# A change to a kernel

A Trainium2 kernel in raw Bass. Each change is traced through the code before it is run; then its result is given, and at the end why.

## The inputs

The reference program's inputs, by name, type and shape:

~~~text
x: float32 [4, 256, 128]
ctx_1024: float32 [4, 512, 128]
mask_BxS2_bk0: bool [4, 512]
mask_BxSxS2_bk1: bool [4, 256, 512]
L0_xattn_Wq: float32 [128, 128]
L0_xattn_bq: float32 [128]
L0_xattn_Wkv: float32 [256, 128]
L0_xattn_bkv: float32 [256]
L0_xattn_qn_w: float32 [8]
L0_xattn_qn_b: float32 [8]
L0_xattn_kn_w: float32 [8]
L0_xattn_kn_b: float32 [8]
L0_xattn_Wo: float32 [128, 128]
L0_xattn_bo: float32 [128]
L0_ffn_Wq: float32 [128, 128]
L0_ffn_bq: float32 [128]
L0_ffn_Wk: float32 [128, 128]
L0_ffn_bk: float32 [128]
L0_ffn_Wv: float32 [128, 128]
L0_ffn_bv: float32 [128]
L0_ffn_Wo: float32 [128, 128]
L0_ffn_bo: float32 [128]
L0_ffn_gW: float32 [128, 8]
L0_ffn_gb: float32 [8]
L0_ffn_W1: float32 [8, 128, 256]
L0_ffn_b1: float32 [8, 256]
L0_ffn_W2: float32 [8, 256, 128]
L0_ffn_b2: float32 [8, 128]
L0_ffn_ln1_g: float32 [128]
L0_ffn_ln1_b: float32 [128]
L0_ffn_ln2_g: float32 [128]
L0_ffn_ln2_b: float32 [128]
L1_xattn_Wq: float32 [128, 16, 8]
L1_xattn_bq: float32 [16, 8]
L1_xattn_Wk: float32 [128, 16, 8]
L1_xattn_bk: float32 [16, 8]
L1_xattn_Wv: float32 [128, 16, 8]
L1_xattn_bv: float32 [16, 8]
L1_xattn_Wo: float32 [16, 8, 128]
L1_xattn_bo: float32 [128]
L1_ffn_w_router: float32 [128, 8]
L1_ffn_b_router: float32 [8]
L1_ffn_w1: float32 [8, 128, 512]
L1_ffn_b1: float32 [8, 512]
L1_ffn_w2: float32 [8, 512, 128]
L1_ffn_b2: float32 [8, 128]
~~~

## The kernel

This version passes the check below. Parts that the changes do not touch are left out, as marked.

~~~python
import concourse.bass as bass
from concourse import mybir
from contextlib import ExitStack
F32 = mybir.dt.float32
BF16 = mybir.dt.bfloat16
U8 = mybir.dt.uint8
U32 = mybir.dt.uint32
ALU = mybir.AluOpType
ACT = mybir.ActivationFunctionType
AX = mybir.AxisListType
P = 128
B, SQ, SK, D = 4, 256, 512, 128
H, DH = 16, 8
TOK = B * SQ
NT = TOK // P
HU = 4
UPB = H // HU
UNITS = B * UPB
QT = SQ // P
E = 8
CH = 512
QPART = (0, 0, 0, 1, 1, 2)
KPART = (0, 1, 2, 0, 1, 0)
K_RUNS = ((0, 3), (3, 2), (5, 1))
ROW_MASK, ROW_MAX = 64, 96
KROWS = ROW_MAX + 1
VW = 32
MASKED = -(2.0 ** 99)
LOWEST = -3.0e38
ISQ = DH ** -0.5
class Phase:
    def __init__(self, name, nk, sem, qk_norm, mask):
        self.name, self.nk, self.qk_norm, self.mask = name, nk, qk_norm, mask
        self.kw = nk * P
        kc = B * self.kw // CH
        jobs = []
        for c in range(kc):
            jobs.append(("k", c))
            if c < TOK // CH:
                jobs.append(("q", c))
        self.jobs = jobs
        self.vt = B * nk
        s = lambda what: sem(f"{name}_{what}")
        self.w_loaded = s("w_loaded")
        self.proj_ready = s("proj_ready")
        self.u_ready = qk_norm and s("u_ready")
        self.cent_ready = qk_norm and s("cent_ready")
        self.sq_ready = qk_norm and s("sq_ready")
        self.var_ready = qk_norm and s("var_ready")
        self.sd_ready = qk_norm and s("sd_ready")
        self.full_ready = s("full_ready")
        self.hi_ready = s("hi_ready")
        self.rest_ready = s("rest_ready")
        self.mid_ready = s("mid_ready")
        self.parts_ready = s("parts_ready")
        self.kept = [s(f"kept{r}") for r in range(2)]
        self.placed = s("placed")
        self.maskrow_placed = mask != "full" and s("maskrow_placed")
        self.v_ps = s("v_ps")
        self.v_ready = s("v_ready")
        self.v_masked = mask == "key" and s("v_masked")
        self.vcur_ready = s("vcur_ready")
        self.max_ps = s("max_ps")
        self.max_done = s("max_done")
        self.max_row = s("max_row")
        self.max_placed = [s(f"max_placed{r}") for r in range(2)]
        self.st_ps = s("st_ps")
        self.exp_done = s("exp_done")
        self.pv_done = s("pv_done")
        self.o_ready = s("o_ready")
        self.ot_ps = s("ot_ps")
        self.rd_ready = s("rd_ready")
        self.norm_done = s("norm_done")
        self.att_ps = s("att_ps")
        self.att_ready = s("att_ready")
        self.out_ps = s("out_ps")
        self.out_done = s("out_done")
def batches(a, j):
    kind, c = a.jobs[j]
    w = a.kw if kind == "k" else SQ
    return range(c * CH // w, (c + 1) * CH // w), w
def kept_total(a, j):
    return sum(16 * len(batches(a, i)[0]) for i in range(j % 2, j + 1, 2))
def placed_total(a):
    return sum(16 * len(batches(a, j)[0]) * len(K_RUNS if a.jobs[j][0] == "k" else QPART)
               for j in range(len(a.jobs)))
class NormSemaphores:
    def __init__(self, sem):
        self.var_ready = sem("norm_var_ready")
        self.sd_ready = sem("norm_sd_ready")
        self.done = sem("norm_done")
        self.t_ps = sem("norm_t_ps")
        self.t_ready = sem("norm_t_ready")
class Norm:
    def __init__(self, i, halves_before, tiles_before, shared):
        self.i, self.half0, self.tile0 = i, halves_before, tiles_before
        self.var_ready, self.sd_ready, self.done = shared.var_ready, shared.sd_ready, shared.done
        self.t_ps, self.t_ready = shared.t_ps, shared.t_ready
class GateSemaphores:
    def __init__(self, sem):
        self.logit_ps = sem("gate_logit_ps")
        self.shifted = sem("gate_shifted")
        self.gate_exp = sem("gate_exp")
        self.weight_ready = sem("gate_weight_ready")
        self.wt_ps = sem("gate_wt_ps")
        self.wt_ready = sem("gate_wt_ready")
        self.b2_ps = sem("gate_b2_ps")
        self.acc_ready = sem("gate_acc_ready")
class Moe:
    def __init__(self, i, ft, sem, gates, act, topk):
        self.i, self.ft, self.act, self.topk, self.gates = i, ft, act, topk, gates
        s = lambda what: sem(f"moe{i}_{what}")
        self.small_loaded = s("small_loaded")
        self.w_loaded = [s(f"w_loaded{r}") for r in range(2)]
        self.up_ps = s("up_ps")
        self.hid_ready = s("hid_ready")
        self.down_ps = s("down_ps")
        self.down_done = s("down_done")
def build(nc, I, out):
    ctx = ExitStack()
    with ctx:
        sb = lambda name, shape, dt=F32: ctx.enter_context(nc.sbuf_tensor(name, shape, dt))
        sem = lambda name: ctx.enter_context(nc.semaphore(name))
        PS = ctx.enter_context(nc.psum_tensor("PS", [P, 8, CH], F32))
        Kop = sb("Kop", [P, B * H, SK], BF16)
        Qop = sb("Qop", [P, B * H, SQ], BF16)
        Kself = Kop[:].rearrange("p a (c k) -> p (a c) k", k=SQ)[:, 0:B * H, :]
        scratch = sb("scratch", [P, 16 * CH])
        X = sb("X", [P, NT, D])
        XN = sb("XN", [P, NT, D])
        XB = sb("XB", [P, NT, D])
# ... lines 132 to 134 left out
        parts = sb("parts", [P, 2, 3, CH], BF16)
        Vall = sb("Vall", [P, B * H, 4, DH + 1])
        Vcur = sb("Vcur", [P, 2, 4, HU, VW])
        mqk = sb("mqk", [P, B * QT, SK], BF16)
        mkq = sb("mkq", [P, B * 2, 2 * SQ], BF16)
        osb = sb("osb", [P, 2, SQ])
        mst = sb("mst", [P, 2, 32], BF16)
        mtr = sb("mtr", [P, 2, 32], BF16)
        ident = sb("ident", [P, P])
        identb = sb("identb", [P, P], BF16)
# ... lines 145 to 165 left out
        W = {}
# ... lines 167 to 184 left out
        prob = scratch[:].rearrange("p (r c) -> p r c", r=2)
# ... lines 186 to 190 left out
        pool_rows = sem("pool_rows")
# ... lines 192 to 198 left out
        A = [Phase("ax", 4, sem, True, "key"), Phase("as", 2, sem, False, None),
# ... lines 200 to 203 left out
        N = [Norm(i, 2 * (i - (i > 3)), NT * i + (i > 2), norms) for i in range(6)]
        gate_sems = GateSemaphores(sem)
        M = [Moe(0, 2, sem, gate_sems, ACT.Relu, 2), Moe(1, 4, sem, gate_sems, ACT.Gelu, 1)]
        identb_ready = sem("identb_ready")
        mqk_ready = sem("mqk_ready")
        bcast = lambda ap, n: ap.partition_broadcast(n)
        kept_q = nc.dram_tensor("kept_q", (B, 3 * DH, H, SQ), BF16, kind="Internal").ap()
        kept_k = {nk: nc.dram_tensor(f"kept_k{nk}", (B, 3 * DH, H, nk * P), BF16, kind="Internal").ap()
# ... lines 212 to 214 left out
        def _(sp):
# ... lines 216 to 236 left out
            def place_parts(a):
                def place(j):
                    sp.wait_ge(a.kept[j % 2], kept_total(a, j))
                    k = a.jobs[j][0] == "k"
                    op = (Kop if a.nk == 4 else Kself) if k else Qop
                    back = (kept_k[a.nk] if k else kept_q)
                    for b in batches(a, j)[0]:
                        for first, n in (K_RUNS if k else [(t, 1) for t in range(len(QPART))]):
                            part = (KPART if k else QPART)[first]
                            sp.dma_start(op[first * DH:(first + n) * DH, b * H:(b + 1) * H, :],
                                         back[b, part * DH:(part + n) * DH, :, :]).then_inc(a.placed, 16)
                for j, (kind, c) in enumerate(a.jobs):
# ... lines 249 to 251 left out
                    for i, b in enumerate(bs):
                        sp.dma_start(back[b].rearrange("(s d) h t -> (d h) s t", s=3),
                                     parts[:, j % 2, :, i * w:(i + 1) * w]).then_inc(a.kept[j % 2], 16)
                    if j:
                        place(j - 1)
                place(len(a.jobs) - 1)
            def place_max(a, u, par, half):
                sp.wait_ge(a.max_row, u + 1)
                for g in range(4):
                    dst = Qop[ROW_MAX:ROW_MAX + 1, bass.ds(u * HU, HU), :].rearrange(
                        "o h (q g j) -> o (h q) g j", q=QT, g=4)[:, :, g, :]
                    sp.dma_start(dst, mtr[32 * g:32 * g + HU * QT, par, :]).then_inc(a.max_placed[par], 16)
            def attention(a):
                if a.mask == "key":
                    sp.wait_ge(maskrow_ready, 1)
                    for h in range(H):
                        sp.dma_start(
                            Kop[ROW_MASK:ROW_MASK + 1, :, :].rearrange("o (b h) k -> o b h k", h=H)[:, :, h, :],
                            maskrow.rearrange("o (b k) -> o b k", b=B)).then_inc(a.maskrow_placed, 16)
                place_parts(a)
                place_max(a, 0, 0, 0)
                place_max(a, 1, 1, 0)
                with sp.Fori(1, UNITS // 2) as k:
                    place_max(a, 2 * k, 0, k)
                    place_max(a, 2 * k + 1, 1, k)
            def experts(i, m):
                def load(e, slot, name):
                    w = m.ft * P
                    sp.dma_start(w1s[:, slot, 0:w + m.ft], I[f"w1{i}"][bass.ds(e, 1), :, :].rearrange("e p f -> p (e f)")).then_inc(m.w_loaded[slot], 16)
                    sp.dma_start(w2s[:, slot, 0:w], I[f"w2{i}"][bass.ds(e, 1), :, :].rearrange("e p f -> p (e f)")).then_inc(m.w_loaded[slot], 16)
                load(0, 0, "")
                load(1, 1, "")
                with sp.Fori(1, E // 2) as k:
                    sp.wait_ge(m.down_ps, (2 * k - 1) * NT)
                    load(2 * k, 0, "")
                    sp.wait_ge(m.down_ps, 2 * k * NT)
                    load(2 * k + 1, 1, "")
            attention(A[0])
            sp.wait_ge(A[0].pv_done, UNITS)
            sp.dma_start(mkq_raw, I["mask1_kq"]).then_inc(masks_loaded, 16)
            sp.wait_ge(zerorow_ready, 1)
            for h in range(H):
                sp.dma_start(
                    Kop[ROW_MASK:ROW_MASK + 1, :, :].rearrange("o (b h) k -> o b h k", h=H)[:, :, h, :],
                    zrow.rearrange("o (b k) -> o b k", b=B)).then_inc(A[1].maskrow_placed, 16)
            attention(A[1])
            sp.wait_ge(A[1].pv_done, UNITS)
            experts(0, M[0])
            sp.wait_ge(M[0].down_ps, E * NT)
            attention(A[2])
            sp.wait_ge(A[2].pv_done, UNITS)
            experts(1, M[1])
            sp.wait_ge(M[1].down_done, E * NT)
            sp.dma_start(out.rearrange("(t p) d -> p t d", p=P), XB[:]).then_inc(stored, 16)
            sp.wait_ge(stored, 16)
        @block.gpsimd
        def _(pool):
            nc.gpsimd.memset(Qop[32:64, :, :].bitcast(F32), 0.0).then_inc(pool_rows, 1)
            pool.wait_ge(pool_rows, 1)
            nc.gpsimd.memset(Qop[64:96, :, :], 1.0).then_inc(pool_rows, 1)
            pool.wait_ge(pool_rows, 2)
            nc.gpsimd.memset(Kop[96:128, 0:32, :], -1.0).then_inc(pool_rows, 1)
            pool.wait_ge(pool_rows, 3)
            nc.gpsimd.memset(Vcur[:], 0.0)
            nc.gpsimd.memset(mst[:], 0.0)
            nc.gpsimd.memset(eps6[:], 1e-6)
            nc.gpsimd.memset(zrow, 0.0).then_inc(zerorow_ready, 1)
            for e in range(E):
                nc.gpsimd.memset(iota[:, e:e + 1], float(e))
            nc.gpsimd.memset(Vall[:], 1.0).then_inc(pool_const, 1)
            pool.wait_ge(masks_loaded, 16 * 3)
            nc.gpsimd.tensor_scalar(mqk[:], mraw, MASKED, None,
                                    ALU.mult).then_inc(mqk_ready, 1)
            def stage(a, u, par, first=False):
                if not first:
                    pool.wait_ge(a.pv_done, u - 1)
                src = Vall[:, bass.ds(u * HU, HU), 0:a.nk, :].rearrange("p h k d -> p k h d")
                last = nc.gpsimd.tensor_copy(Vcur[:, par, 0:a.nk, :, 0:DH + 1], src)
                last.then_inc(a.vcur_ready, 1)
            for a in A:
                if a.mask == "key":
                    pool.wait_ge(a.v_ready, a.vt)
                    pool.wait_ge(dve_const, 1)
                    for t in range(a.vt):
                        b, k = divmod(t, a.nk)
                        v = Vall[:, b * H:(b + 1) * H, k, :]
                        nc.gpsimd.tensor_scalar(v, v, keep[:, t:t + 1], None, ALU.mult).then_inc(a.v_masked, 1)
                    pool.wait_ge(a.v_masked, a.vt)
                else:
                    pool.wait_ge(a.v_ready, a.vt)
                stage(a, 0, 0, True)
                stage(a, 1, 1, True)
                with pool.Fori(1, UNITS // 2) as k:
                    stage(a, 2 * k, 0)
                    stage(a, 2 * k + 1, 1)
                if a.mask == "key":
                    pool.wait_ge(a.vcur_ready, UNITS)
                    nc.gpsimd.memset(Vall[:], 1.0).then_inc(pool_const, 1)
        @block.scalar
        def _(act):
            def norm_sd(n):
                act.wait_ge(n.var_ready, n.i + 1)
                nc.scalar.activation(sd[:], veps[:], ACT.Sqrt).then_inc(n.sd_ready, 1)
            def norm_transposed(n):
                for half in range(2):
                    act.wait_ge(n.t_ps, n.half0 + half + 1)
                    nc.scalar.copy(xT[:, half * CH:(half + 1) * CH], PS[:, 6 + half, :]).then_inc(n.t_ready, 1)
            def prepare(a):
                nj = len(a.jobs)
                if a.qk_norm:
                    act.wait_ge(pool_const, 1)
                    for j in range(nj):
                        act.wait_ge(a.cent_ready, j + 1)
                        nc.scalar.copy(cbuf[:, j, :], PS[:, j, :])
                        nc.scalar.activation(ubuf[:, j, :], PS[:, j, :], ACT.Square).then_inc(a.sq_ready, 1)
                    for j in range(nj):
                        act.wait_ge(a.var_ready, j + 1)
                        nc.scalar.activation(ubuf[:, j, :], PS[:, j, :], ACT.Sqrt, bias=eps6[:]).then_inc(a.sd_ready, 1)
                for j in range(nj):
                    r = j % 2
                    act.wait_ge(a.full_ready, j + 1)
                    if j >= 2:
                        act.wait_ge(a.kept[r], kept_total(a, j - 2))
                    nc.scalar.copy(parts[:, r, 0, :], ubuf[:, j, :]).then_inc(a.hi_ready, 1)
                    act.wait_ge(a.rest_ready, j + 1)
                    nc.scalar.copy(parts[:, r, 1, :], rbuf[:, r, :]).then_inc(a.mid_ready, 1)
            def exps(a, u, par, first=False):
                if not first:
                    act.wait_ge(a.pv_done, u - 1)
                for i in range(a.nk):
                    act.wait_ge(a.st_ps, u * a.nk + i + 1)
                    bank = 2 + 2 * (i % 2)
                    nc.scalar.activation(prob[:, par, i * 2 * CH:(i + 1) * 2 * CH],
                                         PS[:, bank:bank + 2, :], ACT.Exp).then_inc(a.exp_done, 1)
            def evacuate(a, u, par, first=False):
                act.wait_ge(a.pv_done, u + 1)
                if not first:
                    act.wait_ge(a.ot_ps, u - 1)
                nc.scalar.copy(osb[:, par, :], PS[:, 6, 0:SQ]).then_inc(a.o_ready, 1)
            def attention(i, a):
                exps(a, 0, 0, True)
                exps(a, 1, 1, True)
                evacuate(a, 0, 0, True)
                exps(a, 2, 0)
                evacuate(a, 1, 1, True)
                with act.Fori(1, UNITS // 2 - 1) as k:
                    exps(a, 2 * k + 1, 1)
                    evacuate(a, 2 * k, 0)
                    exps(a, 2 * k + 2, 0)
                    evacuate(a, 2 * k + 1, 1)
                exps(a, UNITS - 1, 1)
                evacuate(a, UNITS - 2, 0)
                evacuate(a, UNITS - 1, 1)
                for half in range(2):
                    act.wait_ge(a.att_ps, half + 1)
                    nc.scalar.mul(xT[:, half * CH:(half + 1) * CH], PS[:, half, :],
                                  ISQ if i == 2 else 1.0).then_inc(a.att_ready, 1)
            def gates(m):
                act.wait_ge(m.gates.shifted, m.i + 1)
                nc.scalar.activation(gl[1][:], gl[0][:], ACT.Exp).then_inc(m.gates.gate_exp, 1)
                act.wait_ge(m.gates.wt_ps, m.i + 1)
                nc.scalar.copy(wT[:].rearrange("e (a c) -> e a c", a=2), PS[0:E, 1:3, :]).then_inc(m.gates.wt_ready, 1)
            def experts(i, m):
                def hidden(e, j, n0):
                    c = j % 2
                    if n0 is not None:
                        act.wait_ge(m.down_ps, n0)
                    for f in range(m.ft):
                        act.wait_ge(m.up_ps, (e * 2 + c) * m.ft + f + 1)
                        bank = (j * m.ft + f) % 4
                        nc.scalar.activation(hid[:, c, f, :], PS[:, bank, :], m.act,
                                             bias=w1s[:, j // 2, m.ft * P + f:m.ft * P + f + 1]).then_inc(m.hid_ready, 1)
# ... lines 424 to 454 left out
        def _(dve):
            steps = [0]
            def link(ins):
                steps[0] += 1
                ins.then_inc(dve_step, 1)
                dve.wait_ge(dve_step, steps[0])
            def count(ins):
                steps[0] += 1
                ins.then_inc(dve_step, 1)
            def sync():
                dve.wait_ge(dve_step, steps[0])
            V = nc.vector
            def over_tiles(t):
                return t[:].unsqueeze(1).to_broadcast([P, NT, D])
# ... lines 469 to 504 left out
            def split(a, j):
                r = j % 2
                dve.wait_ge(a.hi_ready, j + 1)
                V.tensor_tensor(rbuf[:, r, :], ubuf[:, j, :], parts[:, r, 0, :],
                                ALU.subtract).then_inc(a.rest_ready, 1)
                dve.wait_ge(a.mid_ready, j + 1)
                V.tensor_tensor(parts[:, r, 2, :], rbuf[:, r, :], parts[:, r, 1, :],
                                ALU.subtract).then_inc(a.parts_ready, 1)
            def values(i, a):
                if i == 0:
                    dve.wait_ge(pool_const, 1)
                if i == 1:
                    dve.wait_ge(pool_const, 2)
                for t in range(a.vt):
                    b, k = divmod(t, a.nk)
                    if t % 4 == 0:
                        dve.wait_ge(a.v_ps, t // 4 + 1)
                    V.tensor_tensor(Vall[:, b * H:(b + 1) * H, k, 0:DH],
                                    PS[:, 6 + t // 4 % 2, t % 4 * D:(t % 4 + 1) * D].rearrange("p (h d) -> p h d", d=DH),
                                    W[f"bv{i}"][:].rearrange("p (h d) -> p h d", d=DH), ALU.add).then_inc(a.v_ready, 1)
            def maxima(a, u, par, first=False):
                if not first:
                    dve.wait_ge(a.max_row, u - 1)
                for s in range(2 * a.nk):
                    dve.wait_ge(a.max_ps, u * 2 * a.nk + s + 1)
                    if a.nk == 4:
                        V.tensor_reduce(mst[:, par, s:s + 1], PS[:, s % 2, :], AX.X, ALU.max).then_inc(a.max_done, 1)
                    else:
                        hp, q = divmod(s, 2)
                        V.tensor_reduce(mst[:, par, 4 * hp + q:4 * hp + q + 3:2],
                                        PS[:, s % 2, :].rearrange("p (h k) -> p h k", h=2), AX.X,
                                        ALU.max).then_inc(a.max_done, 1)
                dve.wait_ge(a.max_done, (u + 1) * 2 * a.nk)
                if not first:
                    dve.wait_ge(a.max_placed[par], (u - par) * 32)
                V.transpose(mtr[:, par, :], mst[:, par, :]).then_inc(a.max_row, 1)
            def normalise(a, u, par, first=False):
                dve.wait_ge(a.ot_ps, u + 1)
                o = PS[:, 7, :].rearrange("p (r q h c) -> p r q h c", r=2, q=QT, h=HU)[:, 0]
                rd = rden[:, par, :].rearrange("p (q h) -> p q h", q=QT)
                V.reciprocal(rd, o[:, :, :, DH]).then_inc(a.rd_ready, 1)
                dve.wait_ge(a.rd_ready, u + 1)
                dst = att[:, bass.ds(u // UPB, 1), :, bass.ds(u % UPB * HU * DH, HU * DH)].rearrange(
                    "p b q (h d) -> p (b q) h d", h=HU)
                V.tensor_tensor(dst, o[:, :, :, 0:DH],
                                rd.unsqueeze(3).to_broadcast([P, QT, HU, DH]), ALU.mult).then_inc(a.norm_done, 1)
            def attention(i, a):
                maxima(a, 0, 0, True)
                maxima(a, 1, 1, True)
                maxima(a, 2, 0)
                maxima(a, 3, 1)
                maxima(a, 4, 0)
                if i == 0:
                    dve.wait_ge(mqk_ready, 1)
                normalise(a, 0, 0)
                with dve.Fori(1, UNITS // 2 - 2) as k:
                    maxima(a, 2 * k + 3, 1)
                    normalise(a, 2 * k - 1, 1)
                    maxima(a, 2 * k + 4, 0)
                    normalise(a, 2 * k, 0)
                maxima(a, UNITS - 1, 1)
                for u in range(UNITS - 5, UNITS):
                    normalise(a, u, u % 2)
            def project_out(i, a, res, dst):
                for t in range(NT):
                    dve.wait_ge(a.out_ps, t // 4 + 1)
                    V.tensor_tensor(dst[:, t, :], PS[:, 2 + t // 4, t % 4 * D:(t % 4 + 1) * D], res[:, t, :],
                                    ALU.add).then_inc(a.out_done, 1)
                dve.wait_ge(a.out_done, NT)
            def gates(i, m, res):
# ... lines 575 to 604 left out
                V.tensor_tensor(XB[:], PS[:, 3:5, :].rearrange("p a (t d) -> p (a t) d", d=D), res[:],
                                ALU.add).then_inc(m.gates.acc_ready, 1)
                dve.wait_ge(m.gates.acc_ready, m.i + 1)
            def experts(i, m):
                def add(e, first=False):
                    for t in range(NT):
                        n = e * NT + t
                        dve.wait_ge(m.down_ps, n + 1)
                        if not first:
                            dve.wait_ge(m.down_done, n + 1 - NT)
                        V.scalar_tensor_tensor(XB[:, t, :], PS[:, 4 + t % 4, 0:D],
                                               gw_[:, t, bass.ds(e, 1)], XB[:, t, :],
                                               ALU.mult, ALU.add).then_inc(m.down_done, 1)
                add(0, True)
                with dve.Fori(1, E) as e:
                    add(e)
                dve.wait_ge(m.down_done, E * NT)
            dve.wait_ge(masks_loaded, 16 * 3)
            V.memset(Kop[32:64, :, :].bitcast(F32), 0.0)
            V.memset(Kop[64:96, :, :].bitcast(F32), 0.0)
            V.memset(Kop[96:128, 32:64, :], -1.0)
            V.tensor_copy(keep[:], keepraw[:]).then_inc(dve_const, 1)
            link(V.tensor_copy(maskrow, maskrow_raw))
            V.tensor_scalar(maskrow, maskrow, 1.0, -MASKED, ALU.subtract, ALU.mult).then_inc(maskrow_ready, 1)
# ... lines 629 to 668 left out
        def _(pe):
            mm = nc.tensor.matmul
            def norm_transpose(n, extra=0):
                pe.wait_ge(const_loaded, 16 * 8)
                for half in range(2):
                    pe.wait_ge(n.done, n.tile0 + 4 * half + 4)
                    if extra:
                        pe.wait_ge(n.done, n.tile0 + NT + extra)
                    for t in range(4 * half, 4 * half + 4):
                        last = nc.tensor.transpose(PS[:, 6 + half, t % 4 * P:(t % 4 + 1) * P], XN[:, t, :], ident[:])
                    last.then_inc(n.t_ps, 1)
            def prepare(i, a, n):
                pe.wait_ge(a.w_loaded, 16 * 8)
                pe.wait_ge(ctx_loaded, 16)
                for j, (kind, c) in enumerate(a.jobs):
                    src = xT if kind == "q" else a.src
                    if j == 0 or src is xT:
                        pe.wait_ge(n.t_ready, n.half0 + 2)
                    mm(PS[:, j, :], W[f"{kind}{i}"][:], src[:, c * CH:(c + 1) * CH], start=True, stop=True).then_inc(a.proj_ready, 1)
                if a.qk_norm:
                    for j in range(len(a.jobs)):
                        pe.wait_ge(a.u_ready, j + 1)
                        mm(PS[:, j, :], cmat[:], ubuf[:, j, :], start=True, stop=True).then_inc(a.cent_ready, 1)
                    for j in range(len(a.jobs)):
                        pe.wait_ge(a.sq_ready, j + 1)
                        mm(PS[:, j, :], gmat[:], ubuf[:, j, :], start=True, stop=True).then_inc(a.var_ready, 1)
                for t in range(a.vt):
                    if t % 4 == 0 and t >= 8:
                        pe.wait_ge(a.v_ready, t - 4)
                    last = mm(PS[:, 6 + t // 4 % 2, t % 4 * D:(t % 4 + 1) * D], a.src[:, t * P:(t + 1) * P],
                              W[f"v{i}"][:], start=True, stop=True)
                    if t % 4 == 3:
                        last.then_inc(a.v_ps, 1)
            def max_slot(a, u, s, par, first=False):
                n = u * 2 * a.nk + s
                if not (first and s < 2):
                    pe.wait_ge(a.max_done, n - 1)
                if a.nk == 4:
                    h, q = divmod(s, 2)
                    full = a.mask == "full"
                    if full:
                        mm(PS[:, s % 2, :], identb[:], mqk[:, bass.ds(u // UPB * QT + q, 1), :].rearrange("p o k -> p (o k)"),
                           start=True, stop=False)
                    last = mm(PS[:, s % 2, :], Qop[0:ROW_MAX, bass.ds(u * HU + h, 1), q * P:(q + 1) * P].rearrange("p o q -> p (o q)"),
                              Kop[0:ROW_MAX, bass.ds(u * HU + h, 1), :].rearrange("p o k -> p (o k)"), start=not full, stop=True)
                else:
                    hp, q = divmod(s, 2)
                    for i in range(2):
                        h = 2 * hp + i
                        last = mm(PS[:, s % 2, i * SQ:(i + 1) * SQ],
                                  Qop[0:ROW_MAX, bass.ds(u * HU + h, 1), q * P:(q + 1) * P].rearrange("p o q -> p (o q)"),
                                  Kself[0:ROW_MAX, bass.ds(u * HU + h, 1), :].rearrange("p o k -> p (o k)"), start=True, stop=True)
                last.then_inc(a.max_ps, 1)
            def score_slot(a, u, s, par, first=False):
                n = u * a.nk + s
                if not (first and s < 2):
                    pe.wait_ge(a.exp_done, n - 1)
                for half in range(2):
                    bank = 2 + 2 * (s % 2) + half
                    if a.mask == "full":
                        mm(PS[:, bank, :], identb[:], mkq[:, bass.ds(u // UPB * 2 + half, 1), :].rearrange("p o k -> p (o k)"),
                           start=True, stop=False, skip_group_check=True)
                    for kk in range(2):
                        if a.nk == 4:
                            h, kt, K = s, 2 * half + kk, Kop
                        else:
                            h, kt, K = 2 * s + half, kk, Kself
                        last = mm(PS[:, bank, kk * SQ:(kk + 1) * SQ],
                                  K[0:KROWS, bass.ds(u * HU + h, 1), kt * P:(kt + 1) * P].rearrange("p o k -> p (o k)"),
                                  Qop[0:KROWS, bass.ds(u * HU + h, 1), :].rearrange("p o q -> p (o q)"),
                                  start=a.mask != "full", stop=True, skip_group_check=True)
                last.then_inc(a.st_ps, 1)
            def value_tile(a, u, par, kt):
                for h in range(HU):
                    last = mm(PS[32 * h:32 * h + 32, 6, 0:SQ], Vcur[:, par, kt, h, :],
                              prob[:, par, (h * a.nk + kt) * SQ:(h * a.nk + kt + 1) * SQ],
                              start=kt == 0, stop=kt == a.nk - 1)
                if kt == a.nk - 1:
                    last.then_inc(a.pv_done, 1)
            def to_tokens(a, u, par, first=False):
                pe.wait_ge(a.o_ready, u + 1)
                if not first:
                    pe.wait_ge(a.norm_done, u)
                for q in range(QT):
                    last = nc.tensor.transpose(PS[:, 7, q * P:(q + 1) * P], osb[:, par, q * P:(q + 1) * P], ident[:])
                last.then_inc(a.ot_ps, 1)
            def step(a, u, par, half, maxes=True, scores=True, values=True, tokens=True, first=False, ftok=False):
                if scores:
                    pe.wait_ge(a.max_placed[par], half * 64 + 64)
                if tokens:
                    to_tokens(a, u - 2, par, ftok)
                for i in range(a.nk):
                    if maxes:
                        max_slot(a, u + 2, 2 * i, par)
                        max_slot(a, u + 2, 2 * i + 1, par)
                    if scores:
                        score_slot(a, u, i, par, first)
                    if values:
                        if i == 0:
                            pe.wait_ge(a.exp_done, u * a.nk)
                            pe.wait_ge(a.vcur_ready, u)
                            if not first_values(u):
                                pe.wait_ge(a.o_ready, u - 1)
                        value_tile(a, u - 1, 1 - par, i)
            def first_values(u):
                return isinstance(u, int) and u == 1
            def attention(i, a):
                pe.wait_ge(a.placed, placed_total(a))
                if i < 2:
                    pe.wait_ge(a.maskrow_placed, 16 * H)
                pe.wait_ge(a.v_ready, a.vt)
                if i == 1:
                    pe.wait_ge(mkq_ready, 1)
                if a.mask == "full":
                    pe.wait_ge(mqk_ready, 1)
                for u in range(2):
                    for s in range(2 * a.nk):
                        max_slot(a, u, s, u % 2, first=u == 0)
                step(a, 0, 0, 0, values=False, tokens=False, first=True)
                step(a, 1, 1, 0, tokens=False)
                step(a, 2, 0, 1, ftok=True)
                with pe.Fori(1, UNITS // 2 - 2) as k:
                    step(a, 2 * k + 1, 1, k)
                    step(a, 2 * k + 2, 0, k + 1)
                step(a, UNITS - 3, 1, UNITS // 2 - 2)
                step(a, UNITS - 2, 0, UNITS // 2 - 1, maxes=False)
                step(a, UNITS - 1, 1, UNITS // 2 - 1, maxes=False)
                step(a, UNITS, 0, 0, maxes=False, scores=False)
                to_tokens(a, UNITS - 1, 1)
                pe.wait_ge(a.norm_done, UNITS)
                for half in range(2):
                    for t in range(4 * half, 4 * half + 4):
                        last = nc.tensor.transpose(PS[:, half, t % 4 * P:(t % 4 + 1) * P], att[:, t // QT, t % QT, :], ident[:])
                    last.then_inc(a.att_ps, 1)
                for t in range(NT):
                    if t % 4 == 0:
                        pe.wait_ge(a.att_ready, t // 4 + 1)
                    last = mm(PS[:, 2 + t // 4, t % 4 * D:(t % 4 + 1) * D], xT[:, t * P:(t + 1) * P], W[f"o{i}"][:],
                       start=True, stop=True)
                    if t % 4 == 3:
                        last.then_inc(a.out_ps, 1)
# ... lines 810 to 825 left out
                def up(e, j, first=False):
                    c = j % 2
                    if c == 0:
                        pe.wait_ge(m.w_loaded[j // 2], (e - j // 2) * 16 + 32)
                    for f in range(m.ft):
                        n = (e * 2 + c) * m.ft + f
                        if not (first and c * m.ft + f < 4):
                            pe.wait_ge(m.hid_ready, n - 3)
                        mm(PS[:, (j * m.ft + f) % 4, :], w1s[:, j // 2, f * P:(f + 1) * P],
                           xT[:, c * CH:(c + 1) * CH], start=True, stop=True).then_inc(m.up_ps, 1)
                def down(e, j, first=False):
                    c = j % 2
                    pe.wait_ge(m.hid_ready, (e * 2 + c + 1) * m.ft)
                    for t in range(4):
                        n = e * NT + 4 * c + t
                        if not (first and c == 0):
                            pe.wait_ge(m.down_done, n - 3)
                        for f in range(m.ft):
                            last = mm(PS[:, 4 + t, 0:D], hid[:, c, f, t * P:(t + 1) * P],
                                      w2s[:, j // 2, f * D:(f + 1) * D], start=f == 0, stop=f == m.ft - 1)
                        last.then_inc(m.down_ps, 1)
# ... lines 847 to 879 left out
def kernel(**inputs):
# ... lines 881 to 884 left out
    rows = lambda a: np.ascontiguousarray(a)
# ... lines 886 to 894 left out
    def up(w, b, ft):
        return rows(np.concatenate([w, b.reshape(E, ft, P).transpose(0, 2, 1)], 2))
    def down(w, ft):
        return rows(w.reshape(E, ft, P, D).transpose(0, 2, 1, 3).reshape(E, P, ft * D))
    a = {
# ... lines 900 to 902 left out
        "mask0_col": rows(m0.reshape(B * SK // P, P).T),
        "mask1_qk": rows(m1.reshape(B * QT, P, SK).transpose(1, 0, 2)),
        "mask1_kq": rows(m1.reshape(B, SQ, SK // P, P).transpose(3, 0, 2, 1).reshape(P, B * 2, 2 * SQ)),
        "ident": np.eye(P, dtype=np.float32), "cmat": centre, "gmat": mean,
        "lnw": rows(np.stack([heads(g[x0 + n]) for n in ("qn_w", "qn_b", "kn_w", "kn_b")], 1)),
        "wq0": by_dim(g[x0 + "Wq"].T), "wk0": by_dim(Wkv[:D].T), "wv0": rows(Wkv[D:].T), "wo0": rows(g[x0 + "Wo"].T),
        "bq0": col(by_dim(g[x0 + "bq"])), "bk0": col(by_dim(bkv[:D])), "bv0": rows(bkv[D:]), "bo0": g[x0 + "bo"],
# ... lines 910 to 917 left out
        "gateW1": g[f1 + "w_router"], "gateB1": g[f1 + "b_router"], "b21": g[f1 + "b2"],
        "w11": up(g[f1 + "w1"], g[f1 + "b1"], 4), "w21": down(g[f1 + "w2"], 4),
    }
    nc = bacc.Bacc("TRN2", target_bir_lowering=False, num_devices=1, dynamic_dma_scratch_size=4096)
    aps = {n: nc.dram_tensor("in_" + n, v.shape, mybir.dt.from_np(v.dtype), kind="ExternalInput").ap()
           for n, v in a.items()}
    out = nc.dram_tensor("out", (TOK, D), F32, kind="ExternalOutput").ap()
# ... lines 925 to 928 left out
~~~

## The check

Each version is built for the chip and then run in the instruction-level simulator with its race detector on. The run must end, and the outputs must be finite and agree with the reference within bounds. A version can fail by a data race, a semaphore race, a deadlock, NaN or inf, wrong values, a read of memory that it has not written, or a refusal by the build. The simulator fills memory that was never written with NaN and refuses most reads of bytes that still belong to an earlier tile.

## Change 1, to the kernel above

~~~diff
--- before.py
+++ after.py
@@ -27,6 +27,7 @@
 VW = 32
 MASKED = -(2.0 ** 99)
 LOWEST = -3.0e38
+ONES_PAIR = 1.0019378662109375
 ISQ = DH ** -0.5
 class Phase:
     def __init__(self, name, nk, sem, qk_norm, mask):
@@ -60,8 +61,11 @@
         self.v_ready = s("v_ready")
         self.v_masked = mask == "key" and s("v_masked")
         self.vcur_ready = s("vcur_ready")
+        self.mcur_ready = mask == "full" and s("mcur_ready")
         self.max_ps = s("max_ps")
         self.max_done = s("max_done")
+        self.max_half = mask == "full" and s("max_half")
+        self.max_col = mask == "full" and s("max_col")
         self.max_row = s("max_row")
         self.max_placed = [s(f"max_placed{r}") for r in range(2)]
         self.st_ps = s("st_ps")
@@ -138,6 +142,10 @@
         mqk = sb("mqk", [P, B * QT, SK], BF16)
         mkq = sb("mkq", [P, B * 2, 2 * SQ], BF16)
         osb = sb("osb", [P, 2, SQ])
+        mcur = sb("mcur", [P, 2, QT, SK], BF16)
+        junk = parts[:].rearrange("p r s c -> p (r s) c")
+        mstf = sb("mstf", [P, 2, 32])
+        gate = sb("gate", [P, 2, 4])
         mst = sb("mst", [P, 2, 32], BF16)
         mtr = sb("mtr", [P, 2, 32], BF16)
         ident = sb("ident", [P, P])
@@ -263,6 +271,10 @@
                     sp.dma_start(dst, mtr[32 * g:32 * g + HU * QT, par, :]).then_inc(a.max_placed[par], 16)
             def attention(a):
                 if a.mask == "key":
+                    sp.wait_ge(pool_rows, B + 1)
+                    for half in range(2):
+                        sp.dma_start(Kop[ROW_MAX:ROW_MAX + 1, half * 32:(half + 1) * 32, :].rearrange("o a k -> o (a k)").bitcast(F32),
+                                     I["minus_ones"]).then_inc(a.maskrow_placed, 16)
                     sp.wait_ge(maskrow_ready, 1)
                     for h in range(H):
                         sp.dma_start(
@@ -306,12 +318,9 @@
             sp.wait_ge(stored, 16)
         @block.gpsimd
         def _(pool):
-            nc.gpsimd.memset(Qop[32:64, :, :].bitcast(F32), 0.0).then_inc(pool_rows, 1)
-            pool.wait_ge(pool_rows, 1)
-            nc.gpsimd.memset(Qop[64:96, :, :], 1.0).then_inc(pool_rows, 1)
-            pool.wait_ge(pool_rows, 2)
-            nc.gpsimd.memset(Kop[96:128, 0:32, :], -1.0).then_inc(pool_rows, 1)
-            pool.wait_ge(pool_rows, 3)
+            for b in range(B):
+                nc.gpsimd.memset(Kop[:, b * H:(b + 1) * H, :].bitcast(F32), 0.0).then_inc(pool_rows, 1)
+            nc.gpsimd.memset(Qop[:].bitcast(F32), ONES_PAIR).then_inc(pool_rows, 1)
             nc.gpsimd.memset(Vcur[:], 0.0)
             nc.gpsimd.memset(mst[:], 0.0)
             nc.gpsimd.memset(eps6[:], 1e-6)
@@ -328,6 +337,11 @@
                 src = Vall[:, bass.ds(u * HU, HU), 0:a.nk, :].rearrange("p h k d -> p k h d")
                 last = nc.gpsimd.tensor_copy(Vcur[:, par, 0:a.nk, :, 0:DH + 1], src)
                 last.then_inc(a.vcur_ready, 1)
+            def stage_mask(a, u, par, first=False):
+                if a.mask == "full":
+                    if not first:
+                        pool.wait_ge(a.max_row, u - 1)
+                    nc.gpsimd.tensor_copy(mcur[:, par, :, :], mqk[:, bass.ds(u // UPB * QT, QT), :]).then_inc(a.mcur_ready, 1)
             for a in A:
                 if a.mask == "key":
                     pool.wait_ge(a.v_ready, a.vt)
@@ -339,11 +353,19 @@
                     pool.wait_ge(a.v_masked, a.vt)
                 else:
                     pool.wait_ge(a.v_ready, a.vt)
+                stage_mask(a, 0, 0, True)
+                stage_mask(a, 1, 1, True)
                 stage(a, 0, 0, True)
                 stage(a, 1, 1, True)
-                with pool.Fori(1, UNITS // 2) as k:
+                stage_mask(a, 2, 0)
+                stage_mask(a, 3, 1)
+                with pool.Fori(1, UNITS // 2 - 1) as k:
                     stage(a, 2 * k, 0)
+                    stage_mask(a, 2 * k + 2, 0)
                     stage(a, 2 * k + 1, 1)
+                    stage_mask(a, 2 * k + 3, 1)
+                stage(a, UNITS - 2, 0)
+                stage(a, UNITS - 1, 1)
                 if a.mask == "key":
                     pool.wait_ge(a.vcur_ready, UNITS)
                     nc.gpsimd.memset(Vall[:], 1.0).then_inc(pool_const, 1)
@@ -378,11 +400,10 @@
             def exps(a, u, par, first=False):
                 if not first:
                     act.wait_ge(a.pv_done, u - 1)
-                for i in range(a.nk):
-                    act.wait_ge(a.st_ps, u * a.nk + i + 1)
-                    bank = 2 + 2 * (i % 2)
-                    nc.scalar.activation(prob[:, par, i * 2 * CH:(i + 1) * 2 * CH],
-                                         PS[:, bank:bank + 2, :], ACT.Exp).then_inc(a.exp_done, 1)
+                for s in range(2 * a.nk):
+                    act.wait_ge(a.st_ps, u * 2 * a.nk + s + 1)
+                    nc.scalar.activation(prob[:, par, s * CH:(s + 1) * CH], PS[:, 4 + s % 2, :],
+                                         ACT.Exp).then_inc(a.exp_done, 1)
             def evacuate(a, u, par, first=False):
                 act.wait_ge(a.pv_done, u + 1)
                 if not first:
@@ -525,16 +546,31 @@
             def maxima(a, u, par, first=False):
                 if not first:
                     dve.wait_ge(a.max_row, u - 1)
-                for s in range(2 * a.nk):
-                    dve.wait_ge(a.max_ps, u * 2 * a.nk + s + 1)
-                    if a.nk == 4:
-                        V.tensor_reduce(mst[:, par, s:s + 1], PS[:, s % 2, :], AX.X, ALU.max).then_inc(a.max_done, 1)
-                    else:
-                        hp, q = divmod(s, 2)
-                        V.tensor_reduce(mst[:, par, 4 * hp + q:4 * hp + q + 3:2],
-                                        PS[:, s % 2, :].rearrange("p (h k) -> p h k", h=2), AX.X,
-                                        ALU.max).then_inc(a.max_done, 1)
-                dve.wait_ge(a.max_done, (u + 1) * 2 * a.nk)
+                if a.mask == "full":
+                    dve.wait_ge(a.mcur_ready, u + 1)
+                    dve.wait_ge(mqk_ready, 1)
+                    for s in range(2 * a.nk):
+                        if s % 2 == 0:
+                            dve.wait_ge(a.max_ps, u * 2 * a.nk + s + 2)
+                            V.memset(gate[:, par, s // 2:s // 2 + 1], 0.0)
+                        V.tensor_tensor_reduce(out=junk[:, s % 4, :], in0=PS[:, s % 4, :], in1=mcur[:, par, s % 2, :],
+                                               scale=1.0, scalar=LOWEST, op0=ALU.add, op1=ALU.max,
+                                               accum_out=mstf[:, par, s:s + 1]).then_inc(
+                                                   a.max_done if s % 2 else a.max_half, 1)
+                    dve.wait_ge(a.max_done, (u + 1) * a.nk)
+                    V.tensor_copy(mst[:, par, 0:2 * a.nk], mstf[:, par, 0:2 * a.nk]).then_inc(a.max_col, 1)
+                    dve.wait_ge(a.max_col, u + 1)
+                else:
+                    for p in range(a.nk):
+                        dve.wait_ge(a.max_ps, u * 2 * a.nk + 2 * p + 2)
+                        banks = PS[:, p % 2 * 2:p % 2 * 2 + 2, :]
+                        if a.nk == 4:
+                            V.tensor_reduce(mst[:, par, 2 * p:2 * p + 2], banks, AX.X, ALU.max).then_inc(a.max_done, 1)
+                        else:
+                            V.tensor_reduce(mst[:, par, 4 * p:4 * p + 4].rearrange("p (i q) -> p q i", q=2),
+                                            banks.rearrange("p q (i k) -> p q i k", i=2), AX.X,
+                                            ALU.max).then_inc(a.max_done, 1)
+                    dve.wait_ge(a.max_done, (u + 1) * a.nk)
                 if not first:
                     dve.wait_ge(a.max_placed[par], (u - par) * 32)
                 V.transpose(mtr[:, par, :], mst[:, par, :]).then_inc(a.max_row, 1)
@@ -620,9 +656,6 @@
                     add(e)
                 dve.wait_ge(m.down_done, E * NT)
             dve.wait_ge(masks_loaded, 16 * 3)
-            V.memset(Kop[32:64, :, :].bitcast(F32), 0.0)
-            V.memset(Kop[64:96, :, :].bitcast(F32), 0.0)
-            V.memset(Kop[96:128, 32:64, :], -1.0)
             V.tensor_copy(keep[:], keepraw[:]).then_inc(dve_const, 1)
             link(V.tensor_copy(maskrow, maskrow_raw))
             V.tensor_scalar(maskrow, maskrow, 1.0, -MASKED, ALU.subtract, ALU.mult).then_inc(maskrow_ready, 1)
@@ -699,44 +732,36 @@
                               W[f"v{i}"][:], start=True, stop=True)
                     if t % 4 == 3:
                         last.then_inc(a.v_ps, 1)
-            def max_slot(a, u, s, par, first=False):
+            def max_slot(a, u, s, first=False):
+                n = u * 2 * a.nk + s
+                if s % 2 == 0 and not (first and s < 4):
+                    pe.wait_ge(a.max_done, u * a.nk + s // 2 - 1)
+                bank = s % 4
+                hp, q = divmod(s, 2)
+                if a.nk == 4:
+                    last = mm(PS[:, bank, :], unit_head(Qop, u, hp, ROW_MAX, q * P, P),
+                              unit_head(Kop, u, hp, ROW_MAX, 0, SK), start=True, stop=True)
+                else:
+                    for i in range(2):
+                        last = mm(PS[:, bank, i * SQ:(i + 1) * SQ], unit_head(Qop, u, 2 * hp + i, ROW_MAX, q * P, P),
+                                  unit_head(Kself, u, 2 * hp + i, ROW_MAX, 0, SQ), start=True, stop=True)
+                last.then_inc(a.max_ps, 1)
+            def unit_head(op, u, h, rows, first, n):
+                return op[0:rows, bass.ds(u * HU + h, 1), first:first + n].rearrange("p o c -> p (o c)")
+            def score_slot(a, u, s, first=False):
                 n = u * 2 * a.nk + s
                 if not (first and s < 2):
-                    pe.wait_ge(a.max_done, n - 1)
-                if a.nk == 4:
-                    h, q = divmod(s, 2)
-                    full = a.mask == "full"
-                    if full:
-                        mm(PS[:, s % 2, :], identb[:], mqk[:, bass.ds(u // UPB * QT + q, 1), :].rearrange("p o k -> p (o k)"),
-                           start=True, stop=False)
-                    last = mm(PS[:, s % 2, :], Qop[0:ROW_MAX, bass.ds(u * HU + h, 1), q * P:(q + 1) * P].rearrange("p o q -> p (o q)"),
-                              Kop[0:ROW_MAX, bass.ds(u * HU + h, 1), :].rearrange("p o k -> p (o k)"), start=not full, stop=True)
-                else:
-                    hp, q = divmod(s, 2)
-                    for i in range(2):
-                        h = 2 * hp + i
-                        last = mm(PS[:, s % 2, i * SQ:(i + 1) * SQ],
-                                  Qop[0:ROW_MAX, bass.ds(u * HU + h, 1), q * P:(q + 1) * P].rearrange("p o q -> p (o q)"),
-                                  Kself[0:ROW_MAX, bass.ds(u * HU + h, 1), :].rearrange("p o k -> p (o k)"), start=True, stop=True)
-                last.then_inc(a.max_ps, 1)
-            def score_slot(a, u, s, par, first=False):
-                n = u * a.nk + s
-                if not (first and s < 2):
                     pe.wait_ge(a.exp_done, n - 1)
-                for half in range(2):
-                    bank = 2 + 2 * (s % 2) + half
-                    if a.mask == "full":
-                        mm(PS[:, bank, :], identb[:], mkq[:, bass.ds(u // UPB * 2 + half, 1), :].rearrange("p o k -> p (o k)"),
-                           start=True, stop=False, skip_group_check=True)
-                    for kk in range(2):
-                        if a.nk == 4:
-                            h, kt, K = s, 2 * half + kk, Kop
-                        else:
-                            h, kt, K = 2 * s + half, kk, Kself
-                        last = mm(PS[:, bank, kk * SQ:(kk + 1) * SQ],
-                                  K[0:KROWS, bass.ds(u * HU + h, 1), kt * P:(kt + 1) * P].rearrange("p o k -> p (o k)"),
-                                  Qop[0:KROWS, bass.ds(u * HU + h, 1), :].rearrange("p o q -> p (o q)"),
-                                  start=a.mask != "full", stop=True, skip_group_check=True)
+                bank = 4 + s % 2
+                h, kt0 = divmod(2 * s, a.nk)
+                K = Kop if a.nk == 4 else Kself
+                if a.mask == "full":
+                    mm(PS[:, bank, :], identb[:], mkq[:, bass.ds(u // UPB * 2 + s % 2, 1), :].rearrange("p o k -> p (o k)"),
+                       start=True, stop=False, skip_group_check=True)
+                for kk in range(2):
+                    last = mm(PS[:, bank, kk * SQ:(kk + 1) * SQ],
+                              unit_head(K, u, h, KROWS, (kt0 + kk) * P, P), unit_head(Qop, u, h, KROWS, 0, SQ),
+                              start=a.mask != "full", stop=True, skip_group_check=True)
                 last.then_inc(a.st_ps, 1)
             def value_tile(a, u, par, kt):
                 for h in range(HU):
@@ -758,14 +783,14 @@
                 if tokens:
                     to_tokens(a, u - 2, par, ftok)
                 for i in range(a.nk):
-                    if maxes:
-                        max_slot(a, u + 2, 2 * i, par)
-                        max_slot(a, u + 2, 2 * i + 1, par)
-                    if scores:
-                        score_slot(a, u, i, par, first)
+                    for s in (2 * i, 2 * i + 1):
+                        if maxes:
+                            max_slot(a, u + 2, s)
+                        if scores:
+                            score_slot(a, u, s, first)
                     if values:
                         if i == 0:
-                            pe.wait_ge(a.exp_done, u * a.nk)
+                            pe.wait_ge(a.exp_done, u * 2 * a.nk)
                             pe.wait_ge(a.vcur_ready, u)
                             if not first_values(u):
                                 pe.wait_ge(a.o_ready, u - 1)
@@ -775,15 +800,13 @@
             def attention(i, a):
                 pe.wait_ge(a.placed, placed_total(a))
                 if i < 2:
-                    pe.wait_ge(a.maskrow_placed, 16 * H)
+                    pe.wait_ge(a.maskrow_placed, 16 * (H + 2 * (i == 0)))
                 pe.wait_ge(a.v_ready, a.vt)
                 if i == 1:
                     pe.wait_ge(mkq_ready, 1)
-                if a.mask == "full":
-                    pe.wait_ge(mqk_ready, 1)
                 for u in range(2):
                     for s in range(2 * a.nk):
-                        max_slot(a, u, s, u % 2, first=u == 0)
+                        max_slot(a, u, s, first=u == 0)
                 step(a, 0, 0, 0, values=False, tokens=False, first=True)
                 step(a, 1, 1, 0, tokens=False)
                 step(a, 2, 0, 1, ftok=True)
@@ -903,6 +926,7 @@
         "mask0_col": rows(m0.reshape(B * SK // P, P).T),
         "mask1_qk": rows(m1.reshape(B * QT, P, SK).transpose(1, 0, 2)),
         "mask1_kq": rows(m1.reshape(B, SQ, SK // P, P).transpose(3, 0, 2, 1).reshape(P, B * 2, 2 * SQ)),
+        "minus_ones": np.full((1, B * H * SK // 4), -ONES_PAIR, np.float32),
         "ident": np.eye(P, dtype=np.float32), "cmat": centre, "gmat": mean,
         "lnw": rows(np.stack([heads(g[x0 + n]) for n in ("qn_w", "qn_b", "kn_w", "kn_b")], 1)),
         "wq0": by_dim(g[x0 + "Wq"].T), "wk0": by_dim(Wkv[:D].T), "wv0": rows(Wkv[D:].T), "wo0": rows(g[x0 + "Wo"].T),
@@ -918,7 +942,7 @@
         "gateW1": g[f1 + "w_router"], "gateB1": g[f1 + "b_router"], "b21": g[f1 + "b2"],
         "w11": up(g[f1 + "w1"], g[f1 + "b1"], 4), "w21": down(g[f1 + "w2"], 4),
     }
-    nc = bacc.Bacc("TRN2", target_bir_lowering=False, num_devices=1, dynamic_dma_scratch_size=4096)
+    nc = bacc.Bacc("TRN2", target_bir_lowering=False, num_devices=1, dynamic_dma_scratch_size=1024)
     aps = {n: nc.dram_tensor("in_" + n, v.shape, mybir.dt.from_np(v.dtype), kind="ExternalInput").ap()
            for n, v in a.items()}
     out = nc.dram_tensor("out", (TOK, D), F32, kind="ExternalOutput").ap()
~~~

### Trace

1. The diff, in order.
 - It adds `ONES_PAIR`, and the semaphores `mcur_ready`, `max_half` and `max_col` for the full mask.
 - It adds `mcur`, `mstf` and `gate`, with `junk` a view over `parts`.
 - SP adds two DMAs into Kop row 96 from `minus_ones`, behind `pool_rows`.
 - Pool clears all of Kop, fills all of Qop, and copies masks into `mcur`.
 - ACT `exps` works on single banks 4 and 5.
 - DVE `maxima` works on banks 0..3 in pairs, with a fused add and max for the full mask. Three DVE memsets go.
 - PE `max_slot`, `score_slot`, `step` and the phase waits are rewritten.
 - The host adds `minus_ones`, and the DMA scratch shrinks.

2. Do the new maximum banks and counts agree? PE: `bank = s % 4`, and at even s it waits for `max_done` at `u * a.nk + s // 2 - 1`. For u=0, s=0 and 2 need no wait. With nk=4, u=0, s=4 waits for 1, so pair 0 has left banks 0,1. At u=7, s=2 it waits for 28, which is pair 27 done; pair 29 reuses the banks of 27. At u=15, s=6 it waits for 62 for pair 63. With nk=2, u=1, s=0 waits for 1 and reuses banks 0,1. DVE waits `max_ps` for `2 * p + 2` within the unit, so both banks are full. Each unit gives nk increments, in the full case from odd s only. The even reduction precedes the odd one on a strict FIFO engine. The counts agree.

3. Do the nk=2 maxima land in the old columns? The old column was 4*hp + q + 2*i. The new output view `"p (i q) -> p q i"` at 4p gives 4p + 2i + q, the same. For nk=4 the columns are 2p and 2p+1.

4. Scores and exponentials. PE uses `bank = 4 + s % 2` and waits for `exp_done` n-1, a distance of two banks. For nk=4, s=5 gives divmod(10,4) = (2,2), the old h=2, half=1. For nk=2, s=3 gives (3,0). ACT writes `prob` at s*CH, the same columns. Units contribute 8 or 4 exponentials, and the value tiles wait for `u * 2 * a.nk`. The last `step` at u=16 waits for 128 with nk=4, exactly all of them. The `prob` half is still guarded by `pv_done` u-1. This agrees.

5. Can the mask staging deadlock? Pool stages masks 0 and 1 without waits, and masks 2 and 3 wait for `max_row` 1 and 2. The loop runs k=1..6: `stage(2)`, mask 4, `stage(3)`, mask 5, up to `stage(12)`, mask 14, `stage(13)`, mask 15. Then stages 14 and 15 follow. Mask 4 sits behind `stage(2)`, which needs `pv_done` 1, given at the end of PE step 1. `maxima(4)` pairs with PE step 2. For u=15, mask 15 sits behind `stage(13)`, needing `pv_done` 12 from step 12, while the slots belong to step 13. No cycle appears.

6. Are the staging buffers safe? `mcur[par]` is rewritten after `max_row` u-1, when unit u-2 has been transposed. Pool reads `mqk` in phase 2 after `v_ready`, which DVE gives after passing `mqk_ready` in phase 0. `mstf`, `mst` and `gate` repeat every two units, behind the same `max_row` wait. DVE waits for `max_done` before reading `mstf`, and for `max_col` before the transpose.

7. Does `junk` overwrite live `parts`? DVE first waits `max_ps`, which follows PE's wait on `placed_total`. The placing DMAs each wait on `kept_total`, so every DMA reading `parts` has landed. Reuse of slot 0 at s=4 waits for `max_ps` of pair 2, issued after `max_done` of pair 0. That closes the reuse too. The fused instruction takes one PSUM input and one SBUF input, which VectorE may do, and it accumulates into fp32.

8. The constant rows. Kop: four memsets give zero everywhere, and the Qop memset brings `pool_rows` to 5. SP waits `B + 1` = 5 before any phase 0 DMA into Kop or Qop, so these writes are ordered. The DVE memsets that went are covered in Kop. Data use 6*8 = 48 rows. Rows 48..63 multiply Q ones by K zeros, giving 0. Row 64 is ones times the mask. Rows 65..95 are ones times zeros. Row 96 needs -1 in K.

9. Does the Qop pattern give bf16 ones? 1.0019378662109375 is 1 + 16256/8388608, and 16256 is 0x3F80. The fp32 word is 0x3F803F80, so both halves are bf16 1.0. Good.

10. Does `-ONES_PAIR` give two -1 values? `"minus_ones": np.full((1, B * H * SK // 4), -ONES_PAIR, np.float32)`. Negation flips only bit 31, so the word is 0xBF803F80. Its high half is 0xBF80, -1.0. Its low half is still 0x3F80, +1.0. Two bf16 values of -1 need 0xBF80BF80, which is about -1.00584. The DMA copies raw words through `.bitcast(F32)`, with no cast to repair them.

11. Which bytes receive it? Each half covers 32 heads * 512 keys = 16384 bf16 = 8192 fp32, and 4*16*512/4 = 8192, so the shape fits. Row 96 of all 64 heads alternates: one parity of the keys holds +1 and the other -1. The 288 awaited by PE, 16*(16+2), matches 16 mask DMAs plus 2. The printed copies of `place` touch only rows below 48, and the mask DMAs only row 64, so nothing shown restores row 96.

12. What does the score become? `score_slot` uses `KROWS` = 97 rows, with Q row 96 holding the row maximum m. One key parity gets s - m and the other s + m. After the exponential, the +1 keys carry an extra factor e^(2m). The denominator is the ones column of Vcur over the same weights, so a factor that differs between keys does not cancel. With m = 2 the factor is about 55, so half of the keys nearly vanish from the average. The `Kself` view reads the same row, so phases 0, 1 and 2 are all affected.

13. Could it become infinite first? That needs s + m above about 88 in fp32. Phase 0 normalises q and k over 8 dimensions, and the scale is 8^-0.5, so ordinary weights give a few units. Masked keys still hold about -6e29 and give 0. Finite is far more likely.

14. Space: `mcur` adds 2*2*512*2 = 4096 bytes per partition, `mstf` 256 and `gate` 32. The total cannot be formed because declarations are left out, partly. What the scratch reduction from 4096 to 1024 allows, the Trainium skill does not say in these terms. The printed DMAs come from SP, and its DMA page places descriptor rings in SBUF for the GpSimd path only.

15. Weighing. Banks, counts, staging and ordering close. The sign constant fails on every schedule: the row that should subtract the maximum adds it for half of the keys. The forecast is a run that ends with finite but wrong outputs. The small remaining doubts are a build limit in unseen allocations and an overflow.

Verdict before the run: it gives wrong values (chance of passing: 3 in 100).

### Result

The version produced NaN or inf.

~~~text
NonfiniteError: dt.float32@PS_set+2560:[[4096, 128], [1, 512]]_acted has 1 nonfinite elements, 0.00152587890625%
~~~

## Trying a fix

Steps 10 to 12 found it: `-ONES_PAIR` makes half of row 96 positive. `PS_set+2560` is bank 5 (5*512), read by `ACT.Exp`; one of 128*512 elements, 0.00152587890625%, is nonfinite, consistent with s + m overflowing. The host constant must hold -1 in both halves.

~~~diff
--- before.py
+++ after.py
@@ -927,5 +927,5 @@
         "mask1_qk": rows(m1.reshape(B * QT, P, SK).transpose(1, 0, 2)),
         "mask1_kq": rows(m1.reshape(B, SQ, SK // P, P).transpose(3, 0, 2, 1).reshape(P, B * 2, 2 * SQ)),
-        "minus_ones": np.full((1, B * H * SK // 4), -ONES_PAIR, np.float32),
+        "minus_ones": np.full((1, B * H * SK // 4), -1.0058441162109375, np.float32),
         "ident": np.eye(P, dtype=np.float32), "cmat": centre, "gmat": mean,
         "lnw": rows(np.stack([heads(g[x0 + n]) for n in ("qn_w", "qn_b", "kn_w", "kn_b")], 1)),
~~~

The new value is -(1 + 49024/8388608), and 49024 is 0xBF80, so the word is 0xBF80BF80 and both halves are bf16 -1. Every key then gets s - m, which cannot grow large. Shape, DMA bytes and semaphore counts stay as they are. The run stopped at an exponential, so a fault hidden in the full-mask maxima or the junk reuse could still show; the trace closes those, and pass is likely. Chance of passing: 88 in 100.

The patched version passed the check.

With both halves of the host word at -1, the run ended and its outputs passed, which confirms that the sign in row 96 caused the nonfinite exponential; the patched version was not run on a chip. The patch cures the fault and gives up no overlap and no part of the change. The run does not show which phase or unit overflowed. No other printed constant has the slip: the positive pair fills Qop correctly.

## Why change 1 failed

The rule comes from the number format: a sign change of an fp32 word flips one bit, so only the upper bf16 of a packed pair turns negative. Before the change the row was filled by `memset(Kop[96:128, 0:32, :], -1.0)` on Pool and its DVE twin on heads 32 to 63, both on the bf16 tensor itself, so no packing was needed.

`max_slot` stops at `ROW_MAX`, so m is formed without row 96, and only `score_slot` with `KROWS` meets the wrong sign. `prepare` also writes and reads bank 5 through `PS[:, j, :]`, but it does not read row 96.

A chip would be harmed too: the DMA copies the same bytes, so the weights would be wrong whether or not one overflowed (not run).

The trace in hindsight. Steps 10 to 12 found the fault. Step 13 misjudged how it would appear: "ordinary weights give a few units" and "Finite is far more likely".

It looked only at phase 0, after step 12 had said that all three phases read the row. The printed `Phase("as", 2, sem, False, None)` has `qk_norm` false, so no normalisation bounds q and k there. Even in phase 0, `lnw` carries weights whose size was not checked.

The code also shows that the subtraction of m is the guard against overflow in `ACT.Exp`. With the sign reversed, a key of the +1 parity reaches s + m, up to 2m, so m near 44 can be enough. One nonfinite element among all the exponentials is enough to stop the run, and it is met before any output is compared. Step 15 took over the wrong forecast of "finite but wrong outputs"; it should have weighed that order and the number of chances.

The input scale is not printed, so overflow could not be called certain. The trace still gave wrong values nearly all the weight. The pass of the patched version, which changes that constant alone, agrees with the steps that closed banks, counts and staging.

To carry over. When a packed pair of bf16 values is written as one fp32 constant, work out the word for each sign, since negating the fp32 changes the sign of the high half only. If the broken term is the maximum subtracted before an exponential, weigh overflow in every phase that uses it, above all those without normalisation.
